# Deeper product ring and a longer reduce lag in the sampling pipeline of the convolution stage

A Trainium2 kernel in raw Bass, reviewed for correctness before it was run.

## The reference

~~~python
import numpy as np
import jax
import jax.numpy as jnp
def _softmax(x, axis=-1):
    return jax.nn.softmax(x, axis=axis)
def _gelu(x):
    return jax.nn.gelu(x, approximate=True)
def _silu(x):
    return jax.nn.silu(x)
def _sigmoid(x):
    return jax.nn.sigmoid(x)
def _layernorm(x, axis=-1, eps=1e-05):
    m = jnp.mean(x, axis=axis, keepdims=True)
    v = jnp.var(x, axis=axis, keepdims=True)
    return (x - m) / jnp.sqrt(v + eps)
def _scatter_add(tgt, idx, src, axis=0):
    return tgt.at[idx].add(src)
def _segment_sum(src, seg, n):
    return jax.ops.segment_sum(src, seg, n)
kernel_name = 'mk_conv_attn_hybrid_d2_conv_nhwc256_r4_64897f'
def setup_inputs(seed: int=0):
    np.random.seed(seed)
    _w = jnp.asarray
    def _rec_inputs():
        import jax
        import jax.numpy as jnp
        _gk = jax.random.key(seed)
        x = 7.22e-05 + 1 * jax.random.normal(jax.random.fold_in(_gk, 1), (8, 16, 16, 64), jnp.float32)
        return x
    x = _rec_inputs()
    def _L0_conv_setup():
        import jax, jax.numpy as jnp
        import numpy as np
        N, H, W, C = (8, 16, 16, 64)
        GC = 8
        G = C // GC
        K = 3
        KK = K * K
        DK = 3
        def _dcnv4(x, dw_w, dw_b, om_w, om_b, vp_w, vp_b, op_w):
            n, h, w, c = x.shape
            xdw = jax.lax.conv_general_dilated(x, dw_w, window_strides=(1, 1), padding='SAME', dimension_numbers=('NHWC', 'HWIO', 'NHWC'), feature_group_count=c) + dw_b
            om = (xdw @ om_w + om_b).reshape(n, h, w, G, KK * 3)
            offset = om[..., :2 * KK].reshape(n, h, w, G, KK, 2)
            mask = om[..., 2 * KK:]
            value = (x @ vp_w + vp_b).reshape(n, h, w, G, GC)
            kg = (jnp.arange(K) - (K - 1) // 2).astype(jnp.float32)
            ky = jnp.repeat(kg, K)
            kx = jnp.tile(kg, K)
            base_y = jnp.arange(h, dtype=jnp.float32).reshape(1, h, 1, 1, 1)
            base_x = jnp.arange(w, dtype=jnp.float32).reshape(1, 1, w, 1, 1)
            py = base_y + ky + offset[..., 1]
            px = base_x + kx + offset[..., 0]
            y0 = jnp.floor(py)
            x0 = jnp.floor(px)
            ty = py - y0
            tx = px - x0
            n_idx = jnp.arange(n).reshape(n, 1, 1, 1, 1)
            g_idx = jnp.arange(G).reshape(1, 1, 1, G, 1)
            def gather(yi, xi):
                valid = (yi >= 0) & (yi <= h - 1) & (xi >= 0) & (xi <= w - 1)
                yc = jnp.clip(yi, 0, h - 1).astype(jnp.int32)
                xc = jnp.clip(xi, 0, w - 1).astype(jnp.int32)
                v = value[n_idx, yc, xc, g_idx]
                return v * valid[..., None].astype(value.dtype)
            v00 = gather(y0, x0)
            v01 = gather(y0, x0 + 1)
            v10 = gather(y0 + 1, x0)
            v11 = gather(y0 + 1, x0 + 1)
            sampled = ((1 - ty) * (1 - tx))[..., None] * v00 + ((1 - ty) * tx)[..., None] * v01 + (ty * (1 - tx))[..., None] * v10 + (ty * tx)[..., None] * v11
            out = jnp.einsum('nhwgkc,nhwgk->nhwgc', sampled, mask).reshape(n, h, w, c)
            return out @ op_w
        key = jax.random.key(seed)
        ks = jax.random.split(key, 6)
        s = 0.02
        return {'x': jax.random.normal(ks[0], (N, H, W, C), jnp.float32), 'dw_w': jax.random.normal(ks[1], (DK, DK, 1, C), jnp.float32) * s, 'dw_b': jnp.zeros((C,), jnp.float32), 'om_w': jax.random.normal(ks[2], (C, G * KK * 3), jnp.float32) * s, 'om_b': jnp.zeros((G * KK * 3,), jnp.float32), 'vp_w': jax.random.normal(ks[3], (C, C), jnp.float32) * s, 'vp_b': jnp.zeros((C,), jnp.float32), 'op_w': jax.random.normal(ks[4], (C, C), jnp.float32) * s}
    _L0_conv_all = _L0_conv_setup()
    _L0_conv_in = {k: v for k, v in _L0_conv_all.items() if k in ('dw_w', 'dw_b', 'om_w', 'om_b', 'vp_w', 'vp_b', 'op_w')}
    del _L0_conv_all
    def _L1_attn_setup():
        import jax, jax.numpy as jnp
        import numpy as np
        B, N, F = (4, 1024, 64)
        key = jax.random.key(seed)
        ks = jax.random.split(key, 7)
        s = 1.0 / np.sqrt(F)
        return {'x': jax.random.normal(ks[0], (B, N, F), dtype=jnp.float32), 'Wq': jax.random.normal(ks[1], (F, F), dtype=jnp.float32) * s, 'bq': jnp.zeros((F,), dtype=jnp.float32), 'Wk': jax.random.normal(ks[2], (F, F), dtype=jnp.float32) * s, 'bk': jnp.zeros((F,), dtype=jnp.float32), 'Wv': jax.random.normal(ks[3], (F, F), dtype=jnp.float32) * s, 'bv': jnp.zeros((F,), dtype=jnp.float32)}
    _L1_attn_all = _L1_attn_setup()
    _L1_attn_in = {k: v for k, v in _L1_attn_all.items() if k in ('Wq', 'bq', 'Wk', 'bk', 'Wv', 'bv')}
    del _L1_attn_all
    def _L1_ffn_setup():
        import jax, jax.numpy as jnp
        import numpy as np
        D_MODEL = 64
        N_EXPERTS = 16
        HIDDEN = 128
        SCALE = 0.02
        key = jax.random.key(seed)
        ks = jax.random.split(key, 5)
        x = jax.random.normal(ks[0], (4, 2048, D_MODEL), dtype=jnp.float32)
        gate_w = jax.random.normal(ks[1], (D_MODEL, N_EXPERTS), dtype=jnp.float32) * SCALE
        gate_b = jnp.zeros((N_EXPERTS,), dtype=jnp.float32)
        w1 = jax.random.normal(ks[2], (N_EXPERTS, D_MODEL, HIDDEN), dtype=jnp.float32) * SCALE
        w2 = jax.random.normal(ks[3], (N_EXPERTS, D_MODEL, HIDDEN), dtype=jnp.float32) * SCALE
        w3 = jax.random.normal(ks[4], (N_EXPERTS, HIDDEN, D_MODEL), dtype=jnp.float32) * SCALE
        return {'x': x, 'gate_w': gate_w, 'gate_b': gate_b, 'w1': w1, 'w2': w2, 'w3': w3}
    _L1_ffn_all = _L1_ffn_setup()
    _L1_ffn_in = {k: v for k, v in _L1_ffn_all.items() if k in ('gate_w', 'gate_b', 'w1', 'w2', 'w3')}
    del _L1_ffn_all
    return {'x': x, 'L0_conv_dw_w': _L0_conv_in['dw_w'], 'L0_conv_dw_b': _L0_conv_in['dw_b'], 'L0_conv_om_w': _L0_conv_in['om_w'], 'L0_conv_om_b': _L0_conv_in['om_b'], 'L0_conv_vp_w': _L0_conv_in['vp_w'], 'L0_conv_vp_b': _L0_conv_in['vp_b'], 'L0_conv_op_w': _L0_conv_in['op_w'], 'L1_attn_Wq': _L1_attn_in['Wq'], 'L1_attn_bq': _L1_attn_in['bq'], 'L1_attn_Wk': _L1_attn_in['Wk'], 'L1_attn_bk': _L1_attn_in['bk'], 'L1_attn_Wv': _L1_attn_in['Wv'], 'L1_attn_bv': _L1_attn_in['bv'], 'L1_ffn_gate_w': _L1_ffn_in['gate_w'], 'L1_ffn_gate_b': _L1_ffn_in['gate_b'], 'L1_ffn_w1': _L1_ffn_in['w1'], 'L1_ffn_w2': _L1_ffn_in['w2'], 'L1_ffn_w3': _L1_ffn_in['w3']}
def reference(x, L0_conv_dw_w, L0_conv_dw_b, L0_conv_om_w, L0_conv_om_b, L0_conv_vp_w, L0_conv_vp_b, L0_conv_op_w, L1_attn_Wq, L1_attn_bq, L1_attn_Wk, L1_attn_bk, L1_attn_Wv, L1_attn_bv, L1_ffn_gate_w, L1_ffn_gate_b, L1_ffn_w1, L1_ffn_w2, L1_ffn_w3):
    import jax
    import jax.numpy as jnp
    def _L0_conv_ref(x, dw_w, dw_b, om_w, om_b, vp_w, vp_b, op_w):
        import jax, jax.numpy as jnp
        import numpy as np
        N, H, W, C = (8, 16, 16, 64)
        GC = 8
        G = C // GC
        K = 3
        KK = K * K
        DK = 3
        def _dcnv4(x, dw_w, dw_b, om_w, om_b, vp_w, vp_b, op_w):
            n, h, w, c = x.shape
            xdw = jax.lax.conv_general_dilated(x, dw_w, window_strides=(1, 1), padding='SAME', dimension_numbers=('NHWC', 'HWIO', 'NHWC'), feature_group_count=c) + dw_b
            om = (xdw @ om_w + om_b).reshape(n, h, w, G, KK * 3)
            offset = om[..., :2 * KK].reshape(n, h, w, G, KK, 2)
            mask = om[..., 2 * KK:]
            value = (x @ vp_w + vp_b).reshape(n, h, w, G, GC)
            kg = (jnp.arange(K) - (K - 1) // 2).astype(jnp.float32)
            ky = jnp.repeat(kg, K)
            kx = jnp.tile(kg, K)
            base_y = jnp.arange(h, dtype=jnp.float32).reshape(1, h, 1, 1, 1)
            base_x = jnp.arange(w, dtype=jnp.float32).reshape(1, 1, w, 1, 1)
            py = base_y + ky + offset[..., 1]
            px = base_x + kx + offset[..., 0]
            y0 = jnp.floor(py)
            x0 = jnp.floor(px)
            ty = py - y0
            tx = px - x0
            n_idx = jnp.arange(n).reshape(n, 1, 1, 1, 1)
            g_idx = jnp.arange(G).reshape(1, 1, 1, G, 1)
            def gather(yi, xi):
                valid = (yi >= 0) & (yi <= h - 1) & (xi >= 0) & (xi <= w - 1)
                yc = jnp.clip(yi, 0, h - 1).astype(jnp.int32)
                xc = jnp.clip(xi, 0, w - 1).astype(jnp.int32)
                v = value[n_idx, yc, xc, g_idx]
                return v * valid[..., None].astype(value.dtype)
            v00 = gather(y0, x0)
            v01 = gather(y0, x0 + 1)
            v10 = gather(y0 + 1, x0)
            v11 = gather(y0 + 1, x0 + 1)
            sampled = ((1 - ty) * (1 - tx))[..., None] * v00 + ((1 - ty) * tx)[..., None] * v01 + (ty * (1 - tx))[..., None] * v10 + (ty * tx)[..., None] * v11
            out = jnp.einsum('nhwgkc,nhwgk->nhwgc', sampled, mask).reshape(n, h, w, c)
            return out @ op_w
        return _dcnv4(x, dw_w, dw_b, om_w, om_b, vp_w, vp_b, op_w)
    def _L1_attn_ref(x, Wq, bq, Wk, bk, Wv, bv):
        import jax, jax.numpy as jnp
        import numpy as np
        B, N, F = (4, 1024, 64)
        q = jnp.einsum('bnf,gf->bng', x, Wq) + bq
        k = jnp.einsum('bnf,gf->bng', x, Wk) + bk
        v = jnp.einsum('bnf,gf->bng', x, Wv) + bv
        scale = jnp.sqrt(jnp.asarray(F, dtype=jnp.float32))
        scores = jnp.einsum('bnd,bmd->bnm', q, k) / scale
        weights = jax.nn.softmax(scores, axis=-1)
        return jnp.einsum('bnm,bmd->bnd', weights, v)
    def _L1_ffn_ref(x, gate_w, gate_b, w1, w2, w3):
        import jax, jax.numpy as jnp
        import numpy as np
        D_MODEL = 64
        N_EXPERTS = 16
        HIDDEN = 128
        SCALE = 0.02
        n_experts = w1.shape[0]
        logits = jnp.einsum('bsd,de->bse', x, gate_w) + gate_b
        probs = jax.nn.softmax(logits, axis=-1)
        top_probs, top_idx = jax.lax.top_k(probs, 2)
        top_probs = top_probs / jnp.sum(top_probs, axis=-1, keepdims=True)
        dispatch = jnp.sum(jax.nn.one_hot(top_idx, n_experts, dtype=x.dtype) * top_probs[..., None], axis=-2)
        h1 = jnp.einsum('bsd,edh->bseh', x, w1)
        h2 = jnp.einsum('bsd,edh->bseh', x, w2)
        hidden = jax.nn.silu(h1) * h2
        expert_out = jnp.einsum('bseh,eho->bseo', hidden, w3)
        return jnp.einsum('bseo,bse->bso', expert_out, dispatch)
    def _gn(v, G=32, eps=1e-05):
        B_, H_, W_, C_ = v.shape
        g = v.reshape(B_, H_, W_, G, C_ // G)
        m = jnp.mean(g, axis=(1, 2, 4), keepdims=True)
        s = jnp.var(g, axis=(1, 2, 4), keepdims=True)
        return ((g - m) / jnp.sqrt(s + eps)).reshape(v.shape)
    def _ln_c(v, eps=1e-06):
        m = jnp.mean(v, axis=-1, keepdims=True)
        s = jnp.var(v, axis=-1, keepdims=True)
        return (v - m) / jnp.sqrt(s + eps)
    def _ln_t(v, eps=1e-05):
        m = jnp.mean(v, axis=-1, keepdims=True)
        s = jnp.var(v, axis=-1, keepdims=True)
        return (v - m) / jnp.sqrt(s + eps)
    def _to_tokens(v):
        B_, H_, W_, C_ = v.shape
        return v.reshape(B_, H_ * W_, C_)
    def _from_tokens(t, like):
        return t.reshape(like.shape)
    x = x + _L0_conv_ref(_gn(x), L0_conv_dw_w, L0_conv_dw_b, L0_conv_om_w, L0_conv_om_b, L0_conv_vp_w, L0_conv_vp_b, L0_conv_op_w)
    t = _to_tokens(x)
    t = t + _L1_attn_ref(_ln_t(t), L1_attn_Wq, L1_attn_bq, L1_attn_Wk, L1_attn_bk, L1_attn_Wv, L1_attn_bv)
    t = t + _L1_ffn_ref(_ln_t(t), L1_ffn_gate_w, L1_ffn_gate_b, L1_ffn_w1, L1_ffn_w2, L1_ffn_w3)
    x = _from_tokens(t, x)
    return x
_drawn_inputs = setup_inputs
def setup_inputs(seed=0):
    import zlib
    import numpy as np
    out = dict(_drawn_inputs(seed))
    spreads = {'L0_conv_dw_b': (0.0, 0.8),
     'L0_conv_om_b': (0.0, 0.8),
     'L0_conv_vp_b': (0.0, 0.8),
     'L1_attn_bq': (0.0, 0.538),
     'L1_attn_bk': (0.0, 0.8),
     'L1_attn_bv': (0.0, 0.1),
     'L1_ffn_gate_b': (0.0, 0.8)}
    factors = {'L0_conv_dw_w': 8.0,
     'L0_conv_om_w': 8.0,
     'L0_conv_vp_w': 8.0,
     'L0_conv_op_w': 7.552,
     'L1_ffn_gate_w': 8.0,
     'L1_ffn_w1': 8.0,
     'L1_ffn_w2': 8.0,
     'L1_ffn_w3': 8.0}
    for name, (base, spread) in spreads.items():
        noise = np.random.default_rng([zlib.crc32(name.encode()), seed]).standard_normal(out[name].shape)
        drawn = base * np.exp(spread * noise) if base else spread * noise
        out[name] = jnp.asarray(drawn.astype(out[name].dtype))
    for name, factor in factors.items():
        out[name] = (out[name] * factor).astype(out[name].dtype)
    return out
~~~

## The kernel before

This version passed the check below.

Parts that the change does not touch are left out, as marked.

~~~python
from contextlib import ExitStack
import concourse.bass as bass
from concourse import mybir
F32 = mybir.dt.float32
F32R = mybir.dt.float32r
BF16 = mybir.dt.bfloat16
ALU = mybir.AluOpType
ACT = mybir.ActivationFunctionType
AX_X = mybir.AxisListType.X
P = 128
IMAGES, H, W, C = 8, 16, 16, 64
PIX = H * W
TT = IMAGES * PIX // P
TPI = PIX // P
GROUPS = 8
GC = C // GROUPS
TAPS = 9
OFFSETS = 2 * TAPS
OMJ = 3 * TAPS
DUO = 2
DUOS = GROUPS // DUO
QUADS = 4
SLABS = IMAGES // 2
SELS = 9
ROWS = 120
BANK = 512
PAIRS = (TAPS + 1) // 2
BATCHES = TAPS
WPI = 2 * BATCHES
TRING, PROD, LAG = 3, 4, 1
EXPERTS, HIDDEN = 16, 128
SCALE = float(C) ** -0.5
GN_EPS, LN_EPS = 1e-5, 1e-5
def positive(value):
    return not isinstance(value, int) or value > 0
def count(eng, value):
    return value if isinstance(value, int) else eng.snap(value)
def spread(ap, dim, n):
    ap = ap.unsqueeze(dim)
    return ap.broadcast_to([n if k == dim else size for k, size in enumerate(ap.shape)])
KEEP = {"pair": P, "fold": 2 * 32, "rows": DUO, "vp_w": 2 * C, "vp_bias": DUO * GC, "op_w": C, "dw": TAPS,
        "dw_bias": 1, "om_b": QUADS, "kernel_at": QUADS}
START = {"om_w": QUADS * P, "sel": SELS * P, "grid": QUADS * PIX}
KEEP_COLS, START_COLS = sum(KEEP.values()), sum(START.values())
def columns(pack):
    ends, end = [], 0
    for width in pack.values():
        ends.append(slice(end, end + width))
        end += width
    return ends
def conv_stage(nc, d, t_tok, pack, pack_in):
    with ExitStack() as ctx:
        def sb(name, shape, dt=F32, where=ctx):
            return where.enter_context(nc.sbuf_tensor(name, shape, dt))
        def sem(name):
            return ctx.enter_context(nc.semaphore(name))
        keep = sb("keep", [P, KEEP_COLS])
        at = dict(zip(KEEP, columns(KEEP)))
        pair = keep[:, at["pair"]]
        fold = keep[:, at["fold"]].rearrange("p (h c) -> p h c", h=2)
        rows = keep[:, at["rows"]]
        vp_w = keep[:, at["vp_w"]].rearrange("p (h c) -> p h c", h=2)
        vp_bias = keep[:, at["vp_bias"]]
        op_w = keep[:, at["op_w"]]
        dw = keep[:, at["dw"]]
        dw_bias = keep[:, at["dw_bias"]]
        om_b = keep[:, at["om_b"]]
        kernel_at = keep[:, at["kernel_at"]]
        start = sb("start", [P, START_COLS])
        ahead = dict(zip(START, columns(START)))
        om_w = start[:, ahead["om_w"]].rearrange("p (q c) -> p q c", q=QUADS)
        sel_f = start[:, ahead["sel"]]
        grid_f = start[:, ahead["grid"]]
        sel = sb("sel", [P, SELS, P], F32R)
        om_bias = sb("om_bias", [P, QUADS])
        x_turned = sb("x_turned", [P, SLABS, H, W])
        xpad = sb("xpad", [P, SLABS, H + 2, W + 2])
        stats = sb("stats", [P, SLABS, 6])
        chan = sb("chan", [P, SLABS, 2])
        gmean = sb("gmean", [P, SLABS])
        gdev = sb("gdev", [P, SLABS])
        gsq = sb("gsq", [P, SLABS])
        gvar = sb("gvar", [P, SLABS])
        gvar_eps = sb("gvar_eps", [P, SLABS])
        minus_half = sb("minus_half", [P, SLABS])
        grstd = sb("grstd", [P, SLABS])
        gshift = sb("gshift", [P, SLABS])
        conv = sb("conv", [P, H, W])
        xv = sb("xv", [P, H, DUO, W])
        om_f = sb("om_f", [P, QUADS, PIX])
        om_r = sb("om_r", [P, QUADS, PIX], F32R)
        v_sb = sb("v_sb", [P, H, DUO, GC])
        vt = [sb(f"vt{i}", [P, 2, DUO, H, 4]) for i in range(2)]
        a = sb("a", [P, TAPS, PIX])
        b = [sb(f"b{i}", [P, TAPS, PIX]) for i in range(2)]
        mask = [sb(f"mask{i}", [P, 2, PIX]) for i in range(2)]
        a_rep = [sb(f"a_rep{i}", [P, DUOS, TAPS, PIX]) for i in range(2)]
        prod = [sb(f"prod{i}", [P, 2, BANK]) for i in range(PROD)]
        d_sb = sb("d_sb", [P, BANK])
        ps_t = [ctx.enter_context(nc.psum_tensor(f"ps_t{i}", [P, 2, BANK], F32)) for i in range(TRING)]
        ps_d = ctx.enter_context(nc.psum_tensor("ps_d", [P, BANK], F32))
        ps_m = ctx.enter_context(nc.psum_tensor("ps_m", [P, BANK], F32))
        x_in = sem("x_in")
        keep_in = sem("keep_in")
        start_in = sem("start_in")
        tokens_in = sem("tokens_in")
        zeroed = sem("zeroed")
        bn_done = sem("bn_done")
        chan_stats = sem("chan_stats")
        pair_sums = sem("pair_sums")
        gn_steps = sem("gn_steps")
        gn_pow = sem("gn_pow")
        xn_ready = sem("xn_ready")
        sel_ready = sem("sel_ready")
        bias_ready = sem("bias_ready")
        taps_done = sem("taps_done")
        xv_ready = sem("xv_ready")
        om_ps = sem("om_ps")
        om_copied = sem("om_copied")
        om_high = sem("om_high")
        om_low = sem("om_low")
        v_ps = sem("v_ps")
        v_done = sem("v_done")
        vt_ready = sem("vt_ready")
        rep_ps = sem("rep_ps")
        rep_out = sem("rep_out")
        a_hat = sem("a_hat")
        a_done = sem("a_done")
        b_done = sem("b_done")
        a_filled = [sem(f"a_filled{k}") for k in range(PAIRS)]
        sampled = sem("sampled")
        weighted = sem("weighted")
        reduced = sem("reduced")
        d_copied = sem("d_copied")
        out_ps = sem("out_ps")
        t_done = sem("t_done")
        xview = d["x"].rearrange("n h w c -> (n h w) c").rearrange("(t p) c -> p t c", p=P)
        inner = lambda s: xpad[:, s, 1:H + 1, 1:W + 1]
        Y, X, M = 0, 1, 2
        REPS = [(Y, 0), (M, 0), (Y, 1), (M, 1), (X, 0), (Y, 2), (M, 2), (Y, 3), (M, 3), (Y, 4), (M, 4),
                (X, 1), (X, 2), (X, 3)]
        JOBS = [("om", 0), ("om", 1), ("v", 0)] + [("rep", r) for r in range(len(REPS))]
        JOBS.insert(2 * LAG + 1, ("out", 0))
        RESIDUAL_AT = 2 * LAG + 1
        TAPS_AT = (4, 5, 7, 8, 10, 11, 13, 14, 16)
        XV_AT = 6
        def pair_taps(k):
            return slice(2 * k, min(2 * k + 2, TAPS))
        def product(w, par):
            return prod[(WPI * par + w) % PROD]
        block = ctx.enter_context(nc.Block())
        @block.sync
        def _(sp):
            sp.dma_start(x_turned[:, :, :, :].rearrange("p s y x -> p (s y x)"), d["x_turned"]).then_inc(x_in, 16)
            sp.dma_start(keep[:, :], d["keep"]).then_inc(keep_in, 16)
            sp.dma_start(start[:, :], d["start"]).then_inc(start_in, 16)
            sp.dma_start(t_tok[:, :, :], xview).then_inc(tokens_in, 16)
            sp.dma_start(pack[:, :], d["attention"]).then_inc(pack_in, 16)
            def fill(n, par):
                used = count(sp, WPI * (n - 1))
                if positive(used):
                    sp.wait_ge(weighted, used)
                for k in range(PAIRS):
                    sp.wait_ge(a_done, PAIRS * n + k + 1)
                    for m in range(DUOS):
                        src = a[32 * m:32 * m + 32, pair_taps(k), :]
                        sp.dma_start(a_rep[par][:, m, pair_taps(k), :],
                                     src.unsqueeze(1).broadcast_to([32, 4, src.shape[1], PIX]))\
                          .then_inc(a_filled[k], 16)
            fill(0, 0)
            fill(1, 1)
            with sp.Fori(1, IMAGES // 2) as it:
                for par in range(2):
                    fill(2 * it + par, par)
        @block.tensor
        def _(pe):
            pe.wait_ge(keep_in, 16)
            pe.wait_ge(chan_stats, SLABS)
            pe.matmul(ps_m[:, 0:SLABS], pair, chan[:, :, 0], start=True, stop=True).then_inc(pair_sums, 1)
            pe.wait_ge(gn_steps, 4)
            pe.matmul(ps_m[:, SLABS:2 * SLABS], pair, gvar[:, :], start=True, stop=True).then_inc(pair_sums, 1)
            def offsets(half, n, slab, par):
                h = 64 * par
                if half == 0:
                    pe.wait_ge(taps_done, TAPS * (slab + 1))
                    if positive(n):
                        pe.wait_ge(rep_out, len(REPS) * n)
                else:
                    pe.wait_ge(om_copied, 2 * n + 1)
                for q in range(2):
                    mm = pe.matmul(ps_m[:, q * PIX:(q + 1) * PIX], om_w[h:h + 64, 2 * half + q, :],
                                   conv[h:h + 64, :, :].rearrange("p y x -> p (y x)"), start=True, stop=True)
                mm.then_inc(om_ps, 1)
            def values(n, slab, par):
                pe.wait_ge(om_copied, 2 * n + 2)
                pe.wait_ge(xv_ready, slab + 1)
                for y in range(H):
                    for m in range(DUOS):
                        mm = pe.matmul(ps_m[32 * m:32 * m + 32, 16 * y:16 * y + 16],
                                       xv[:, y, :, :].rearrange("p r x -> p (r x)"),
                                       vp_w[:, par, 16 * m:16 * m + 16],
                                       start=True, stop=True)
                mm.then_inc(v_ps, 1)
            def output(i, free_sem, free):
                pe.wait_ge(d_copied, i + 1)
                pe.wait_ge(free_sem, free)
                for t in range(TPI):
                    for h in range(2):
                        mm = pe.matmul(ps_m[:, t * C:(t + 1) * C],
                                       d_sb[:, h * PIX + t * P:h * PIX + (t + 1) * P], op_w,
                                       start=h == 0, stop=h == 1)
                mm.then_inc(out_ps, 1)
            def replicate(r, n, free_sem, free):
                kind, k = REPS[r]
                pe.wait_ge(free_sem, free)
                if r in (0, 5):
                    pe.wait_ge(om_low, 2 * n + (1 if r == 0 else 2))
                if k < PAIRS - 1:
                    parts = [(k, 2 * kind), (k, 2 * kind + 1)]
                else:
                    parts = [(0, 6), (1, 7)] if kind == Y else [(2, 8)]
                for s, (q, which) in enumerate(parts):
                    mm = pe.matmul(ps_m[:, s * PIX:(s + 1) * PIX], sel[:, which, :], om_r[:, q, :],
                                   start=True, stop=True)
                mm.then_inc(rep_ps, 1)
            def sample(v, i, par):
                if v == 0:
                    pe.wait_ge(vt_ready, i + 1)
                if v in (0, 2, 4, 6, 8):
                    pe.wait_ge(b_done, PAIRS * i + (1, 3, 4, 5, 2)[v // 2])
                if positive(WPI * i + 2 * v - 1):
                    pe.wait_ge(weighted, WPI * i + 2 * v - 1)
                for m in range(DUOS):
                    r = slice(32 * m, 32 * m + 32)
                    out = ps_t[(2 * v + m // 2) % TRING][:, m % 2, :]
                    if v < BATCHES - 1:
                        mm = pe.matmul(out, vt[par][r, v % 2, :, :, :].rearrange("p j y c -> p (j y c)"),
# ... lines 238 to 284 left out
            def image(i, par, slab, made):
                first_image = isinstance(i, int) and i == 0
                for v in range(BATCHES):
                    sample(v, i, par)
                    job(2 * v, i, par, slab, made)
                    if v >= LAG:
                        reduce(v - LAG, i, par)
                    elif not first_image:
                        reduce(BATCHES + v - LAG, i - 1, 1 - par)
                    job(2 * v + 1, i, par, slab, made)
            pe.wait_ge(start_in, 16)
# ... lines 296 to 308 left out
            image(IMAGES - 1, 1, SLABS, False)
            for v in range(BATCHES - LAG, BATCHES):
                reduce(v, IMAGES - 1, 1)
            output(IMAGES - 1, t_done, IMAGES - 1)
        @block.scalar
        def _(act):
# ... lines 315 to 379 left out
            def image(i, par, slab, made):
# ... lines 381 to 384 left out
                last = None if isinstance(i, int) and i == 0 else i - 1
                if LAG == 1 and last is not None:
                    copy_d(last)
                if made:
                    copy_offsets(1, n)
                    high_offsets(1, n)
                if LAG == 2 and last is not None:
                    copy_d(last)
                if made:
# ... lines 394 to 415 left out
        def _(dve):
# ... lines 417 to 460 left out
            def weight(w, i, par):
                dve.wait_ge(sampled, WPI * i + w + 1)
                v, h = divmod(w, 2)
                if w % 4 == 0:
                    dve.wait_ge(a_filled[v // 2], 16 * DUOS * (i + 1))
                if positive(BATCHES * i + (w - PROD) // 2 + 1):
                    dve.wait_ge(reduced, BATCHES * i + (w - PROD) // 2 + 1)
                t, p = ps_t[w % TRING], product(w, par)
                ms = slice(2 * h, 2 * h + 2)
                if v < BATCHES - 1:
# ... lines 471 to 546 left out
ATTENTION = {"q_w": P, "k_w": P, "v_w": C, "gate_w": EXPERTS, "ident": P, "q_bias": 1, "k_bias": 1,
             "v_bias": C, "gate_bias": EXPERTS, "join": C}
ATTENTION_COLS = sum(ATTENTION.values())
def token_stage(nc, d, out, t_tok, pack, pack_in):
    SLOTS = 8
    DUETS = EXPERTS // 2
    UNITS = EXPERTS * IMAGES
    FIRST = 3
    ROUNDS = FIRST + IMAGES
    FINISH = 4
    PIECE = EXPERTS // 4
    with ExitStack() as ctx:
        def sb(name, shape, dt=F32):
            return ctx.enter_context(nc.sbuf_tensor(name, shape, dt))
        def ps(name):
            return ctx.enter_context(nc.psum_tensor(name, [P, BANK], F32))
        def sem(name):
            return ctx.enter_context(nc.semaphore(name))
# ... lines 565 to 567 left out
        SPLIT = ("q_w", "k_w", "v_w", "gate_w")
# ... lines 569 to 676 left out
        TOP_STEPS = 9
# ... lines 678 to 1219 left out
def laid_out(inputs, np):
# ... lines 1221 to 1241 left out
    four = lambda m: np.ascontiguousarray(np.tile(m, (2, 2)))
# ... lines 1243 to 1259 left out
def program(nc, d, out):
    with ExitStack() as ctx:
        t_tok = ctx.enter_context(nc.sbuf_tensor("t_tok", [P, TT, C], F32))
        pack = ctx.enter_context(nc.sbuf_tensor("attention_pack", [P, ATTENTION_COLS], F32))
        pack_in = ctx.enter_context(nc.semaphore("pack_in"))
        conv_stage(nc, d, t_tok, pack, pack_in)
        token_stage(nc, d, out, t_tok, pack, pack_in)
def kernel(**inputs):
# ... lines 1268 to 1272 left out
    d = {name: nc.dram_tensor(f"in_{name}", a.shape, mybir.dt.from_np(a.dtype), kind="ExternalInput").ap()
         for name, a in arrays.items()}
    out = nc.dram_tensor("out", (IMAGES, H, W, C), F32, kind="ExternalOutput").ap()
# ... lines 1276 to 1279 left out
~~~

## The change

The change gives the convolution stage more slack between its Vector and Tensor work. The ring of weighted products grows from four SBUF tiles to eight, and each batch's reduction is issued two batches behind its sampling instead of one. The tensor queue should then find products already finished when it reaches a reduction. The output job and the residual step move with `LAG` through `2 * LAG + 1`.

~~~diff
--- before.py
+++ after.py
@@ -26,9 +26,9 @@
 BANK = 512
 PAIRS = (TAPS + 1) // 2
 BATCHES = TAPS
 WPI = 2 * BATCHES
-TRING, PROD, LAG = 3, 4, 1
+TRING, PROD, LAG = 3, 8, 2
 EXPERTS, HIDDEN = 16, 128
 SCALE = float(C) ** -0.5
 GN_EPS, LN_EPS = 1e-5, 1e-5
 def positive(value):
~~~

## The check

The check is the build for the chip, then a run in the instruction-level simulator with its race detector on. The run must end, and the outputs must be finite and agree with the reference within bounds. The ways it can end:

A. it passes
B. a data race: two accesses to the same memory (SBUF, PSUM or DRAM) that nothing orders, a PSUM bank conflict among them
C. a semaphore race: a wait that different increments can meet, or an increment or clear that is not ordered with a wait and can change what the wait sees
D. deadlock or hang: instructions wait on each other for ever, whether the build finds the cycle, the simulator stops, or the run times out
E. NaN or inf turns up in an output or on the way
F. wrong values: finite, but they differ from the reference by more than the check allows
G. a read of memory that was never written or still holds another tile's data, or an access out of bounds
H. the build refuses the kernel: no space, an operand or instruction that the hardware rules do not allow, or a check of the builder such as low-precision accumulation
I. the chip stops the program with an error

## The review, before the run

**Space.** `prod` grows from 16 to 32 KiB per partition. The visible conv-stage tensors plus `t_tok` and `pack` come to about 183 KiB. The largest are `a_rep` at 72 KiB, `prod` at 32, `b` at 18, and `start` and `a` at about 10 and 9. The Trainium skill's SBUF page gives about 208 KiB usable, so this fits. PSUM is unchanged at 3×2 + 1 + 1 = 8 banks.

**PSUM ring.** `TRING` stays 3 and 18 % 3 = 0. The wait `weighted >= WPI*i + 2*v - 1` still covers the reuse of `ps_t`. Safe.

**Job order with LAG 2.** `JOBS` has 3 + 14 + 1 = 18 entries, which equals `WPI`. "out" moves to index 5. `reduce(8, i-1)` is issued at v = 1, between jobs 2 and 3, so the output follows it. The scalar queue has an `if LAG == 2` branch that puts `copy_d` after both offset copies. The values job needs `om_copied >= 2n+2`, which comes before that `copy_d`, so no cycle is visible. `RESIDUAL_AT` = 5 coincides with an entry of `TAPS_AT`. That looks harmless, but the code is omitted, as is the choice of `free_sem` in `job`.

**Product ring.** The Vector engine writes `prod`; the Tensor engine reads it in `reduce`, whose body is omitted and presumably indexes it through `product`. The slot is `prod[(WPI * par + w) % PROD]`, where `par` is the image's parity. The release is `dve.wait_ge(reduced, BATCHES * i + (w - PROD) // 2 + 1)`. That wait assumes a slot was last used exactly `PROD` weights earlier in the global order 18·i + w.

The assumption holds only if two images, 36 weights, are a whole number of turns of the ring. With `PROD` 4, 36 % 4 = 0. With `PROD` 8, 36 % 8 = 4.

- Image 0 starts at slot 0 and ends (w = 17) at slot 1. Image 1 starts at slot 2, so this boundary is continuous.
- Image 1 ends with w = 14, 15, 16, 17 in slots 0, 1, 2, 3.
- Image 2 has `par` 0 and starts again at slot 0. A continuous ring would continue at slot 4.

So `weight(0, 2)` overwrites what `weight(14, 1)` wrote, only four weights earlier. Its wait is `reduced >= 18 + (-8)//2 + 1 = 15`, which is image 1's batches 0 to 5. Slot 0 is free only after batch 7, at `reduced >= 17`. Likewise `weight(2, 2)` waits for 16, while slot 2 holds batch 8's product and needs 18. From w = 4 the waits suffice again.

**Does another wait close the gap?** `weight(0, 2)` also needs `sampled >= 37`, from `sample(0, 2)`. With `LAG` 2 the tensor queue issues `sample(0, 2)`, job 0, then `reduce(7, 1)`. The sample therefore precedes the read and orders nothing after it. `sample(1, 2)` likewise precedes `reduce(8, 1)`. `a_filled` comes from `fill(2, 0)`, which waits on `weighted` and `a_done`, not on that reduction.

The Vector engine's write to slots 0 to 3 and the Tensor engine's read are thus unordered. The same happens at the starts of images 4 and 6. If the write lands first, image 1's last batches are summed from image 2's products.

**Deadlock.** Every `reduced` threshold is lower than the true need, so the ring waits cannot hang. Steady state has `weight` of batch v waiting on batch v−4, while the tensor queue runs two behind.

**Semaphores, numerics, reads.** Increment counts per image do not depend on `PROD`. Dtypes and shapes are unchanged. No new uninitialised read is visible.

The least trusted place is `product` with `PROD` 8 at every odd-to-even image boundary. The race detector should report it before the outputs are compared.

Chances: A 5, B 80, C 2, D 5, E 1, F 5, G 1, H 1, I 0.

Forecast: B.

## The result

The version failed with a data race.

~~~text
RaceCondition: Single-core race (core 0)
WRITE(prod0) without proper synchronization with prior op READ(prod0) which is PE instruction #446, but this WRITE is only synchronized with PE instructions through #441.
Prior Instruction I-798 :  PE Matmult wait:S[weighted]>=R[PE_tmp_795] out=[dt.float32@ps_d_set:[[512, 32], [1, 512]]] in=[dt.float32@prod0_set:[[1024, 128], [1, 512]], dt.float32@keep_set+160:[[420, 128], [1, 32]]] start_tensor_calc=False stop_tensor_calc=False tile_size=(128, 32) tile_position=(0, 0) 
Current Instruction I-2579 : DVE TensorTensor wait:S[reduced]>=R[DVE_tmp_2576] out=[dt.float32@prod0_set:[[1024, 128], [1, 1024]]] in=[dt.float32@ps_t0_set:[[1024, 128], [1, 1024]], dt.float32@a_rep0_set:[[9216, 128], [2304, 2], [1, 512]]] op=AluOpType.mult  update:S[weighted]++1
~~~

## The repair

A later version passed the same check. Against the failing version:

~~~diff
--- before.py
+++ after.py
@@ -21,19 +21,19 @@
 DUOS = GROUPS // DUO
 QUADS = 4
 SLABS = IMAGES // 2
 SELS = 9
 ROWS = 120
 BANK = 512
 PAIRS = (TAPS + 1) // 2
 BATCHES = TAPS
 WPI = 2 * BATCHES
-TRING, PROD, LAG = 3, 8, 2
+TRING, PROD, LAG = 3, 6, 2
 EXPERTS, HIDDEN = 16, 128
 SCALE = float(C) ** -0.5
 GN_EPS, LN_EPS = 1e-5, 1e-5
 def positive(value):
     return not isinstance(value, int) or value > 0
 def count(eng, value):
     return value if isinstance(value, int) else eng.snap(value)
 def spread(ap, dim, n):
     ap = ap.unsqueeze(dim)
~~~

## Why

**The fault.** The change sets `TRING, PROD, LAG = 3, 8, 2`. Two lines disagree about what a ring of eight means.

- `product` picks the slot as `prod[(WPI * par + w) % PROD]`, so the count restarts every two images, that is every 36 weights.
- `weight` releases the slot with `dve.wait_ge(reduced, BATCHES * i + (w - PROD) // 2 + 1)`. That line assumes the slot was last used exactly `PROD` weights earlier in a count that never restarts.

The two agree only if 36 is a multiple of `PROD`. It is for 4, but 36 % 8 = 4. Image 1 puts w = 14 in slot (18 + 14) % 8 = 0, and image 2 starts again at slot 0. The old user is four weights back, not eight. `weight(0, 2)` waits for `reduced` >= 18 + (-4) + 1 = 15, but batch 7 of image 1 has been reduced only at 17. The same gap of two batches opens for w = 0 to 3 at every change from an odd to an even image.

**The message.** The write reads `a_rep0` with no offset and `ps_t0`, which is `par` 0, w = 0. It goes to `prod0` and waits on `reduced`. The prior read is a matmul on `prod0` with neither start nor stop set, which fits a middle batch such as 7.

The instruction numbers fit as well. `weight` also waits for `sampled` >= 37, which would be met by the second of the four `sample(0, 2)` matmuls, half a batch. In tensor order there follow:

1. the other two sample matmuls;
2. job 0, `("om", 0)`, with two matmuls;
3. the first matmul of `reduce(7, 1)`, from `reduce(BATCHES + v - LAG, i - 1, 1 - par)`.

That is five instructions later, as 446 is to 441. So, by this count, the latest edge the write has to the tensor queue is the `sampled` wait, which lies just before the read it needed to follow. The message does not name the trip. The same count holds at images 4 and 6.

**The part of `LAG`.** With `LAG` 1 the tensor queue would issue `reduce(7, 1)` before `sample(0, 2)`, and `reduce(8, 1)` before `sample(1, 2)`. The `sampled` waits would then cover the short `reduced` waits by accident. This is reasoned from the code, not run. The longer lag exposes the mismatch; the ring size creates it.

**The repair.** The one changed line sets `PROD` to 6 and keeps `LAG` at 2. Now 36 % 6 = 0, and even 18 % 6 = 0, so every slot is really reused six weights later. `weight(0, 2)` reuses the slot of w = 12, batch 6 of image 1, and waits for 18 - 3 + 1 = 16, which is exactly its reduction. Index and wait agree for every w, so this cures the fault and does not merely hide it from the check. `LAG` and `TRING` did not change between the failing and the passing version, so a lag of two passes with a ring of six.

**Not settled.** The body of `reduce` and the line that increments `sampled` are left out, so the count of five rests on two increments per batch, as the waits imply, and on no standalone wait between the two being numbered. Keeping eight slots with an index that repeats every four images (72 weights, a multiple of 8) should also work; not run.

## On a chip

It could do harm on a chip. The Trainium skill's overview page says that engines run in parallel and synchronise only through semaphores, so VectorE may overwrite `prod0` while TensorE is still held up before `reduce(7, 1)`, and the previous image's sum would then take the new image's products. No chip run is shown, and whether it happens in a given run depends on timing.

## The review in hindsight

The review was right in both letter and place. The deciding step was to test the assumption behind the release wait: "The assumption holds only if two images, 36 weights, are a whole number of turns of the ring." It then put numbers on one boundary, 15 waited for against 17 needed.

It also closed the escape route. It asked whether the `sampled` wait covers the gap and found that the sample "precedes the read and orders nothing after it". The tool's pair #441 and #446 fits that order. It took on trust that the omitted `reduce` indexes through `product`, and said so; the `prod0` read in the message agrees. Its deadlock note overstates one thing: not every `reduced` threshold is lower than the true need, since from w = 4 they meet or exceed it.

## What to carry to other kernels

When a ring's depth changes, check that the slot index and the release wait use the same count. If the index restarts every k uses while the wait counts on, the depth must divide k, or the wait names the wrong earlier user. When a consumer is also issued later, recheck every ring: a wait on another semaphore may have covered a short release wait only because the consumer came first in its queue. Here 8 slots over 36 uses raced, and 6 slots at the same lag passed.
